# A change to a kernel

A Trainium2 kernel in raw Bass. Each change is traced through the code before it is run; then its result is given, and at the end why.

## The inputs

From the reference program:

~~~python
kernel_name = 'mk_cond_resid_d2_seqx_r2_5f345b'
_drawn_inputs = setup_inputs
def setup_inputs(seed: int=0):
    np.random.seed(seed)
    _w = jnp.asarray
    def _rec_inputs():
        import jax
        import jax.numpy as jnp
        _rk = jax.random.key(seed)
        x = -7.109e-05 + 0.9999 * jax.random.normal(jax.random.fold_in(_rk, 1), (128, 128, 1024), jnp.float32)
        _lenS = 128 - jax.random.randint(jax.random.fold_in(_rk, 7), (128,), 0, max(1, 128 // 4) + 1, jnp.int32)
        _lenS2 = 128 - jax.random.randint(jax.random.fold_in(_rk, 8), (128,), 0, max(1, 128 // 4) + 1, jnp.int32)
        itok_B_1_198 = jax.random.randint(jax.random.fold_in(_rk, 11), (128,), 1, 199, jnp.int32)
        itok_B_0_6 = jax.random.randint(jax.random.fold_in(_rk, 12), (128,), 0, 7, jnp.int32)
        return (x, itok_B_1_198, itok_B_0_6)
    x, itok_B_1_198, itok_B_0_6 = _rec_inputs()
    def _L0_cond_setup():
        import jax, jax.numpy as jnp
        import numpy as np
        B, C, T = (128, 128, 1024)
        S, D = (200, 128)
        key = jax.random.key(seed)
        k1, k2, k3 = jax.random.split(key, 3)
        x = jax.random.normal(k1, (B, C, T), dtype=jnp.float32)
        conditions = jax.random.randint(k2, (B,), 0, S, dtype=jnp.int64)
        weights = jax.random.normal(k3, (S, C, D), dtype=jnp.float32) / jnp.sqrt(jnp.float32(C))
        return {'x': x, 'conditions': conditions, 'weights': weights}
    _L0_cond_all = _L0_cond_setup()
    _L0_cond_in = {k: v for k, v in _L0_cond_all.items() if k in ('weights',)}
    del _L0_cond_all
    def _L1_cond_setup():
        import jax, jax.numpy as jnp
        import numpy as np
        B, T, D_IN, D_OUT = (16, 1024, 1024, 1024)
        N_ADAPTERS, RANK = (8, 16)
        key = jax.random.key(seed)
        k_x, k_w, k_a, k_b, k_s, k_idx = jax.random.split(key, 6)
        x = jax.random.normal(k_x, (B, T, D_IN), dtype=jnp.float32)
        W = jax.random.normal(k_w, (D_OUT, D_IN), dtype=jnp.float32) * (1.0 / np.sqrt(D_IN))
        A = jax.random.normal(k_a, (N_ADAPTERS, RANK, D_IN), dtype=jnp.float32) * 0.02
        Bm = jax.random.normal(k_b, (N_ADAPTERS, D_OUT, RANK), dtype=jnp.float32) * 0.02
        scalings = jnp.ones((N_ADAPTERS,), dtype=jnp.float32)
        adapter_idx = jax.random.randint(k_idx, (B,), 0, N_ADAPTERS, dtype=jnp.int32)
        return {'x': x, 'W': W, 'A': A, 'Bm': Bm, 'scalings': scalings, 'adapter_idx': adapter_idx}
    _L1_cond_all = _L1_cond_setup()
    _L1_cond_in = {k: v for k, v in _L1_cond_all.items() if k in ('W', 'A', 'Bm', 'scalings')}
    del _L1_cond_all
    return {'x': x, 'itok_B_1_198': itok_B_1_198, 'itok_B_0_6': itok_B_0_6, 'L0_cond_weights': _L0_cond_in['weights'], 'L1_cond_W': _L1_cond_in['W'], 'L1_cond_A': _L1_cond_in['A'], 'L1_cond_Bm': _L1_cond_in['Bm'], 'L1_cond_scalings': _L1_cond_in['scalings']}
def setup_inputs(seed=0):
    import zlib
    import numpy as np
    out = dict(_drawn_inputs(seed))
    spreads = {'L1_cond_scalings': (1.0, 0.2)}
    factors = {}
    for name, (base, spread) in spreads.items():
        noise = np.random.default_rng([zlib.crc32(name.encode()), seed]).standard_normal(out[name].shape)
        drawn = base * np.exp(spread * noise) if base else spread * noise
        out[name] = jnp.asarray(drawn.astype(out[name].dtype))
    for name, factor in factors.items():
        out[name] = (out[name] * factor).astype(out[name].dtype)
    return out
~~~

## The kernel

This version passes the check below. Parts that the changes do not touch are left out, as marked.

~~~python
from contextlib import ExitStack
import concourse.bass as bass
from concourse import mybir
F32 = mybir.dt.float32
F32R = mybir.dt.float32r
I32 = mybir.dt.int32
ALU = mybir.AluOpType
AF = mybir.ActivationFunctionType
P = 128
HALF = 512
KH = 4
NPROD = 7
def bass_cond_then_lora(nc: bass.Bass, x_t, cond, adapter, cond_w, w_t, a_t, b_t, scalings, out):
    B, _, K, C = x_t.shape
# ... lines 15 to 18 left out
    NP = B // 2
# ... lines 20 to 22 left out
    QUARTER = HALF // 2
# ... lines 24 to 28 left out
    Z11, Z22, Z12, Z21 = range(4)
    with ExitStack() as ctx:
# ... lines 31 to 34 left out
        def sem(name):
            return ctx.enter_context(nc.semaphore(name))
# ... lines 37 to 40 left out
        x_raw0 = sb("x_raw0", [P, 2, K * C], F32)
        with nc.sbuf_tensor("arena", [P, 9216], F32) as arena:
# ... lines 43 to 54 left out
        z_parts = [sb(f"z_parts{s}", [P, 2, HALF], F32R) for s in range(2)]
# ... lines 56 to 59 left out
        wc_hi = sb("wc_hi", [P, 2, D], F32R)
        wc_lo = sb("wc_lo", [P, 2, D], F32R)
        ident = sb("ident", [P, P], F32)
# ... lines 63 to 67 left out
        B11, B12, B22, B21 = (arena[:, 1024 + 2048 * q:1024 + 2048 * (q + 1)] for q in range(4))
        T1 = T2 = N4 = B11
        T3 = B12
        x_raw = (x_raw0[:, :, :], x_raw1[:, :, :])
        out_sb = [out_a[:, 0, :], out_a[:, 1, :], out_b[:, 0, :], out_b[:, 1, :]]
        def quarter(r, c):
# ... lines 74 to 79 left out
        def y_parts(n):
# ... lines 81 to 84 left out
            home, cols = {S1_: (4, 0), S2_: (4, 1), S3_: (5, 0), S4_: (5, 1)}[n]
            cols = slice(cols * QUARTER, (cols + 1) * QUARTER)
# ... lines 87 to 103 left out
        a_ps = [psum(f"a_ps{s}") for s in range(2)]
        b_ps = psum("b_ps")
        d_ps = psum("d_ps")
        c_ps = psum("c_ps")
        xa_ps = psum("xa_ps")
        out_ps = [psum(f"out_ps{h}") for h in range(2)]
        BANK = (0, 1, 0, 2, 0, 1, 0)
        OPENS = (True, True, False, True, False, False, False)
# ... lines 112 to 117 stand in the diff
        b11_loaded = [sem(f"b11_loaded{k}") for k in range(KH)]
        b21_loaded = [sem(f"b21_loaded{h}") for h in range(2)]
        b12_loaded = sem("b12_loaded")
        b22_loaded = [sem(f"b22_loaded{h}") for h in range(2)]
        b_loaded = sem("b_loaded")
        scal_loaded = sem("scal_loaded")
        b_saved = sem("b_saved")
        stored = [sem(f"stored{c}") for c in range(4)]
        zeros_set = sem("zeros_set")
        ident_ready = sem("ident_ready")
        eye_added = sem("eye_added")
        t_ready = sem("t_ready")
        w_hi_ready = sem("w_hi_ready")
        w_lo_ready = sem("w_lo_ready")
# ... lines 132 to 144 left out
        p2_added = sem("p2_added")
# ... lines 146 to 149 left out
        prod_done = sem("prod_done")
# ... lines 151 to 160 left out
        z_hi_ready = sem("z_hi_ready")
        z_lo_ready = sem("z_lo_ready")
        wc_eye_added = sem("wc_eye_added")
        wc_hi_ready = sem("wc_hi_ready")
        wc_lo_ready = sem("wc_lo_ready")
# ... lines 166 to 171 stand in the diff
            def load_x(p, slot):
                sp.dma_start(x_raw[slot], x_t[bass.ds(2 * p, 2), :, :, :].rearrange("b p k c -> p b (k c)")
                             ).then_inc(x_loaded[slot], 16)
            def pick(idx, n, p):
                return [sp.value_load(idx[0:1, bass.ds(2 * p + j, 1)], min_val=0, max_val=n - 1) for j in range(2)]
# ... lines 177 to 187 left out
            def load_b(adapters, j):
                rows = b_scratch[bass.ds(adapters[j], 1), :, :, j * HALF:j * HALF + O].rearrange("a r v o -> (a r v) o")
                for g in range(4):
                    sp.dma_start(b_sel[j][32 * g:32 * (g + 1), :].bitcast(F32), rows).then_inc(b_sel_loaded[j], 16)
            def held(value):
                return value if isinstance(value, int) else sp.snap(value)
            def store(row, c):
                h = CHUNKS[c][1]
                sp.dma_start(out[bass.ds(row, 1), :, h * HALF:(h + 1) * HALF].rearrange("b c t -> (b c) t"),
                             out_sb[c]).then_inc(stored[c], 16)
            def load_w(dst, k0, n, o0, landed):
                sp.dma_start(dst.rearrange("p (k o) -> p k o", k=n),
                             w_t[k0 * P:(k0 + n) * P, o0:o0 + HALF].rearrange("(k p) o -> p k o", p=P)
                             ).then_inc(landed, 16)
            def load_x0(s):
                j, h = s % 2, s // 2
# ... lines 204 to 209 stand in the diff
            load_x0(1)
            load_x0(2)
            load_x0(3)
            load_w(B21[:, 0:1024], KH, 2, 0, b21_loaded[0])
            load_w(B21[:, 1024:2048], KH + 2, 2, 0, b21_loaded[1])
            sp.dma_start(b_raw, b_t).then_inc(b_loaded, 16)
            sp.dma_start(scal[:, :], scalings).then_inc(scal_loaded, 16)
            sp.wait_ge(idx_loaded, 32)
# ... lines 218 to 221 left out
            load_w(B12, 0, KH, HALF, b12_loaded)
            load_wc(conds)
            for c in range(3):
                for v, ready in enumerate((b_hi_ready, b_lo_ready)):
                    sp.wait_ge(ready, c + 1)
                    sp.dma_start(b_scratch[:, :, v, c * HALF:(c + 1) * HALF].rearrange("a r o -> (a r) o"),
# ... lines 228 to 236 stand in the diff
                    conds, adapters = picks(p + 1)
                if loads_a:
                    adapters2 = pick(adapter_sb, NA, p + 2)
                row, before, before1 = held(2 * p), held(2 * p - 2), held(2 * p - 1)
                sp.wait_ge(out_diag_ready, 2 * p)
                store(before1, Z22)
                if loads_x:
                    if slot == 0:
                        sp.wait_ge(x_lo_ready, 6 * p)
                    else:
                        sp.wait_ge(y_lo_ready, 6 * i)
                    sp.wait_ge(xa_done, p + 1)
# ... lines 249 to 252 left out
                sp.wait_ge(out_cross_ready, 2 * p)
                store(before, Z12)
                store(before1, Z21)
                if loads:
                    sp.wait_ge(wc_lo_ready, p + 1)
                    load_wc(conds)
                    sp.wait_ge(lr12_done, p + 1)
                    load_b(adapters, 0)
                    sp.wait_ge(lr1_done, p + 1)
                    load_b(adapters, 1)
                sp.wait_ge(out_diag_ready, 2 * p + 1)
# ... lines 264 to 266 left out
            sp.wait_ge(wc_lo_ready, 1)
            load_wc(conds)
            sp.wait_ge(lr12_done, 1)
            load_b(adapters, 0)
            sp.wait_ge(lr1_done, 1)
# ... lines 272 to 278 stand in the diff
                step(2 * i, i, 1)
                step(2 * i + 1, i, 0)
            step(NP - 2, NP // 2 - 1, 1, loads_x=False)
            step(NP - 1, NP // 2 - 1, 0, loads_x=False, loads=False)
            sp.wait_ge(out_diag_ready, 2 * NP)
# ... lines 284 to 293 stand in the diff
                bank = (a_ps[slot], b_ps, c_ps)[BANK[s]]
                t = slice(k * C, (k + 1) * C)
                for lhs, v in ((x_hi, 0), (x_hi, 1), (x_lo, 0)):
                    mm = nc.tensor.matmul(bank[:, :], lhs[home[s]][:, t], w_parts[s][:, v, k, :],
                                          start=OPENS[s] and k == 0 and v == 0 and lhs is x_hi,
                                          stop=k == KH - 1 and lhs is x_lo, skip_group_check=True)
# ... lines 300 to 321 left out
            def final(p, c):
                j = CHUNKS[c][0]
                pe.wait_ge(z_lo_ready, 4 * p + c + 1)
                zh, zl = z_parts[c % 2][:, 0, :], z_parts[c % 2][:, 1, :]
                o = out_ps[c % 2][:, :]
                nc.tensor.matmul(o, wc_hi[:, j, :], zh, start=True, stop=False)
                nc.tensor.matmul(o, wc_hi[:, j, :], zl, start=False, stop=False)
                nc.tensor.matmul(o, wc_lo[:, j, :], zh, start=False, stop=True).then_inc(final_done, 1)
# ... lines 330 to 340 left out
            def first_pair():
# ... lines 342 to 372 left out
                for k in range(KH):
                    if k % 2 == 0:
                        pe.wait_ge(w_lo_ready, 7 + k // 2)
# ... lines 376 to 380 left out
                for bank, block in ((d_ps, 1), (b_ps, 0)):
                    for k in range(KH):
                        if k % 2 == 0:
                            pe.wait_ge(w_lo_ready, 9 + k // 2)
# ... lines 385 to 392 left out
                low_rank(a_ps[0], 1, 0)
                low_rank(a_ps[0], 1, 1).then_inc(lr1_done, 1)
            def product(s, p, slot, mid=None, second=False):
                if s == 3:
                    pe.wait_ge(y_lo_ready, 1)
# ... lines 398 to 407 stand in the diff
                    if k == 1 and mid is not None:
                        mid()
            def final_z12(p):
                pe.wait_ge(out_diag_ready, 2 * p - 1)
                final(p - 1, Z12)
# ... lines 413 to 415 left out
            def final_z11(p):
                pe.wait_ge(wc_lo_ready, p + 1)
                pe.wait_ge(out_cross_ready, 2 * p - 1)
                final(p, Z11)
            def final_z22(p):
                pe.wait_ge(out_cross_ready, 2 * p)
                final(p, Z22)
            def pair_1():
# ... lines 424 to 429 stand in the diff
                final(0, Z22)
                pe.wait_ge(z_sum_ready, 3)
                product(1, 1, 0, lambda: final_z12(1), second=True)
                pe.wait_ge(m1_ready, 2)
                product(2, 1, 0, lambda: final_z21(1), second=True)
# ... lines 435 to 446 left out
                low_rank(a_ps[1], 1, 1).then_inc(lr1_done, 1)
# ... lines 448 to 472 left out
            def even_pair(p, i, first=False):
# ... lines 474 to 502 left out
                low_rank(a_ps[0], 1, 1).then_inc(lr1_done, 1)
                product(6, p, 1, lambda: final_z11(p))
                final_z22(p)
            def odd_pair(p, i):
                pe.wait_ge(z_lo_ready, 4 * p - 4)
# ... lines 508 to 511 left out
                pe.wait_ge(p2_added, 4 * i)
# ... lines 513 to 525 left out
                low_rank(a_ps[1], 1, 1).then_inc(lr1_done, 1)
# ... lines 527 to 532 left out
            with pe.Fori(2, NP // 2) as i:
                even_pair(2 * i, i)
                odd_pair(2 * i + 1, i)
# ... lines 536 to 542 stand in the diff
                nc.scalar.copy(w_parts[s][:, 0, :, :].rearrange("p k o -> p (k o)")[:, cols], RIGHT[s][:, cols]
                               ).then_inc(w_hi_ready, 1)
# ... lines 545 to 552 left out
            def x_high(s, p, slot, nth, second=False):
                home = OWN if second else HOME
# ... lines 555 to 561 stand in the diff
                nc.scalar.copy(x_hi[home[s]][:, :], left(s, slot)).then_inc(y_hi_ready if s == 3 else x_hi_ready, 1)
            def y_high(n, p, i):
                act.wait_ge(small_done, 7 * i - 6)
                if n == A12_:
                    act.wait_ge(x_loaded[1], 16 * i)
                elif n == A22_:
                    act.wait_ge(x_loaded[0], 16 * (i + 1))
                    act.wait_ge(small_lo_ready, 4)
                else:
                    act.wait_ge(prod_done, 6 * p - 6)
                    act.wait_ge(y_sum_ready, 4 * i - 4 + {S1_: 1, S2_: 2, S4_: 3, S3_: 4}[n])
                nc.scalar.copy(y_parts(n)[0], y_raw(n)).then_inc(y_hi_ready, 1)
            def small_high(n):
                act.wait_ge(small_sum_ready, n + 1)
# ... lines 576 to 582 stand in the diff
                act.wait_ge(small_lo_ready, 4)
                act.wait_ge(m1_ready, p)
                act.wait_ge(small_done, 7 * i - 3)
                nc.scalar.copy(p2_b[:, QUARTER:HALF], c_ps[:, QUARTER:HALF]).then_inc(p2_copied, 1)
            def keep_p4(i):
                act.wait_ge(small_done, 7 * i + 1)
                nc.scalar.copy(p2_b[:, 0:QUARTER], d_ps[:, QUARTER:HALF]).then_inc(p2_copied, 1)
            def z_high(p, c, bank, first=False):
                if c == Z21 and first:
                    act.wait_ge(lr1_done, 1)
                elif c == Z21:
                    act.wait_ge(prod_done, 6 * p)
                else:
                    act.wait_ge(z_sum_ready, 3 * p + c + 1)
                if first and c in (Z11, Z22):
                    act.wait_ge(b_saved, 96)
                else:
                    act.wait_ge(final_done, 4 * p + c - 1)
                src = (m1, m5, u2, bank)[c]
                nc.scalar.copy(z_parts[c % 2][:, 0, :], src[:, :]).then_inc(z_hi_ready, 1)
            def out_copy(p, c, first=False):
                act.wait_ge(final_done, 4 * p + c + 1)
                if not first:
                    act.wait_ge(stored[c], 16 * p)
# ... lines 607 to 613 stand in the diff
                act.wait_ge(prod_done, 6 * p - 5)
                nc.scalar.copy(m1[:, :], bank[:, :]).then_inc(m1_ready, 1)
            def take_m5(p):
                act.wait_ge(prod_done, 6 * p - 4)
                nc.scalar.copy(m5[:, :], b_ps[:, :]).then_inc(m5_ready, 1)
            def take_u2(p, bank):
                act.wait_ge(prod_done, 6 * p - 3)
                nc.scalar.copy(u2[:, :], bank[:, :]).then_inc(u2_ready, 1)
            def xa_high(p, odd, first=False):
                act.wait_ge(xa_done, p + 1)
                if not first:
                    act.wait_ge(lr1_done, p)
                here = slice(odd * C, (odd + 1) * C)
                nc.scalar.copy(xa_t[0][0:64, :], xa_ps[0:64, here]).then_inc(xa_hi_ready, 1)
                nc.scalar.copy(xa_t[1][64:128, :], xa_ps[64:128, here]).then_inc(xa_hi_ready, 1)
            def wc_high(p, first=False):
                act.wait_ge(wc_eye_added, p + 1)
                if not first:
                    act.wait_ge(final_done, 4 * p)
                nc.scalar.copy(wc_hi[:, :, :], wc_raw[:, :, :]).then_inc(wc_hi_ready, 1)
            def load_b11(k):
                act.dma_start(B11[:, HALF * k:HALF * (k + 1)], w_t[k * P:(k + 1) * P, 0:HALF]
                              ).then_inc(b11_loaded[k], 16)
            def load_b1():
                adapter1 = act.value_load(adapter_sb[0:1, 1:2], min_val=0, max_val=NA - 1)
                act.wait_ge(b_saved, 96)
# ... lines 640 to 645 left out
            act.wait_ge(ident_ready, 1)
# ... lines 647 to 650 left out
            for k in range(KH):
                act.wait_ge(eye_added, k + 1)
# ... lines 653 to 661 left out
            nc.scalar.copy(m5[:, :], a_ps[0][:, :]).then_inc(m5_ready, 1)
# ... lines 663 to 668 left out
            for h in range(2):
                act.wait_ge(eye_added, 6 + 2 * h)
                w_high(5, slice(1024 * h, 1024 * (h + 1)))
            xa_high(0, 0, first=True)
            nc.scalar.copy(m1[:, :], a_ps[1][:, :]).then_inc(m1_ready, 1)
            nc.scalar.copy(u2[:, :], a_ps[1][:, :]).then_inc(u2_ready, 1)
# ... lines 675 to 691 stand in the diff
            x_high(3, 1, 0, 1, second=True)
            xa_high(1, 1)
# ... lines 694 to 716 stand in the diff
            x_high(1, 2, 1, 1)
            z_high(1, Z12, a_ps[1])
            out_copy(1, Z11)
            for n in range(4):
                small_high(n)
            def even_pair(p, i, first=False):
                bank = a_ps[0]
                z_high(p - 1, Z21, a_ps[1])
                out_copy(p - 1, Z22)
                x_high(6, p, 1, i)
                y_high(A12_, p, i)
# ... lines 728 to 735 stand in the diff
                if first:
                    take_m5(p)
                    x_high(5, p, 1, i)
# ... lines 739 to 755 left out
            def odd_pair(p, i, last=False):
# ... lines 757 to 775 left out
                z_high(p, Z12, bank)
            even_pair(2, 1, first=True)
            odd_pair(3, 1)
            with act.Fori(2, NP // 2 - 1) as i:
                even_pair(2 * i, i)
# ... lines 781 to 788 stand in the diff
                dve.wait_ge(w_hi_ready, nth)
                nc.vector.tensor_tensor(w_parts[s][:, 1, :, :].rearrange("p k o -> p (k o)")[:, cols],
                                        RIGHT[s][:, cols],
                                        w_parts[s][:, 0, :, :].rearrange("p k o -> p (k o)")[:, cols].bitcast(F32),
                                        ALU.subtract).then_inc(w_lo_ready, 1)
            def right_sum(dst, first, second):
                nc.vector.tensor_tensor(dst, first, second, ALU.subtract).then_inc(t_ready, 1)
            def x0_low(block):
                j, h = block % 2, block // 2
                dve.wait_ge(x0_hi_ready, block + 1)
                nc.vector.tensor_tensor(x_lo[FIRST[block]][:, :], x_raw0[:, j, h * HALF:(h + 1) * HALF],
                                        x_hi[FIRST[block]][:, :].bitcast(F32), ALU.subtract).then_inc(x0_lo_ready, 1)
            def b_low(c):
                src = x_sum[0][:, :] if c == 2 else b_raw[:, c * HALF:(c + 1) * HALF]
                dve.wait_ge(b_hi_ready, c + 1)
                hi, lo = b_parts(c)
                nc.vector.scalar_tensor_tensor(lo, src, scal[:, 0:1], hi.bitcast(F32), ALU.mult, ALU.subtract
                                               ).then_inc(b_lo_ready, 1)
            def x_low(s, p, slot, second=False):
                home = (OWN if second else HOME)[s]
                if s == 3:
                    dve.wait_ge(y_hi_ready, 1)
                else:
                    dve.wait_ge(x_hi_ready, 6 * p + (PLACE if second else MADE)[s] - 5)
                nc.vector.tensor_tensor(x_lo[home][:, :], left(s, slot), x_hi[home][:, :].bitcast(F32), ALU.subtract
                                        ).then_inc(y_lo_ready if s == 3 else x_lo_ready, 1)
            def y_low(n, i):
                hi, lo = y_parts(n)
                dve.wait_ge(y_hi_ready, 6 * i - 5 + n)
                nc.vector.tensor_tensor(lo, y_raw(n), hi.bitcast(F32), ALU.subtract).then_inc(y_lo_ready, 1)
# ... lines 819 to 823 left out
            def add_p1_p6(i):
                dve.wait_ge(small_done, 7 * i - 2)
                dve.wait_ge(m1_ready, 2 * i + 1)
                nc.vector.tensor_tensor(m1[:, :], d_ps[:, :], m1[:, :], ALU.add).then_inc(p2_added, 1)
                dve.wait_ge(p2_added, 4 * i - 3)
                nc.vector.tensor_tensor(m1[:, QUARTER:HALF], d_ps[:, 0:QUARTER], m1[:, QUARTER:HALF], ALU.add
                                        ).then_inc(p2_added, 1)
            def add_p6(i):
                dve.wait_ge(p2_copied, 2 * i - 1)
                nc.vector.tensor_tensor(p2_b[:, QUARTER:HALF], d_ps[:, QUARTER:HALF], p2_b[:, QUARTER:HALF], ALU.add
                                        ).then_inc(p2_added, 1)
# ... lines 835 to 840 left out
            def sum_m1(p, i):
                dve.wait_ge(prod_done, 6 * p - 5)
                dve.wait_ge(p2_copied, 2 * i)
                dve.wait_ge(p2_added, 4 * i)
                nc.vector.tensor_tensor(m1[:, :], a_ps[1][:, :], p2_b[:, :], ALU.add).then_inc(m1_ready, 1)
            def z_sum(p, c, bank, first=False, i=None):
                if c == Z11:
                    dve.wait_ge(lr11_done, p + 1)
                    dve.wait_ge(m1_ready, p + 1)
                    if i is not None:
                        dve.wait_ge(small_done, 7 * i - 1)
                        dve.wait_ge(p2_added, 4 * i - 2)
                elif c == Z22:
                    if first:
                        dve.wait_ge(lr1_done, 1)
                    else:
                        dve.wait_ge(prod_done, 6 * p - 2)
                    dve.wait_ge(m5_ready, p + 1)
                else:
                    dve.wait_ge(lr12_done, p + 1)
                    dve.wait_ge(u2_ready, p + 1)
                    if not first:
                        dve.wait_ge(prod_done, 6 * p - 1)
                acc, held = ((c_ps, m1), (bank, m5), (b_ps, u2))[c]
                nc.vector.tensor_tensor(held[:, :], acc[:, :], held[:, :], ALU.add).then_inc(z_sum_ready, 1)
            def z_low(p, c, bank):
                dve.wait_ge(z_hi_ready, 4 * p + c + 1)
                if c != Z21:
                    dve.wait_ge(z_sum_ready, 3 * p + c + 1)
                src = (m1, m5, u2, bank)[c]
                nc.vector.tensor_tensor(z_parts[c % 2][:, 1, :], src[:, :], z_parts[c % 2][:, 0, :].bitcast(F32),
                                        ALU.subtract).then_inc(z_lo_ready, 1)
            def xa_low(p, odd):
                for j, (here, there) in enumerate(((slice(0, 64), slice(64, 128)), (slice(64, 128), slice(0, 64)))):
                    dve.wait_ge(xa_hi_ready, 2 * p + j + 1)
# ... lines 876 to 881 stand in the diff
                s1, s2 = x_sum[0][:, :], x_sum[1][:, :]
                first, second = {1: (a21, a22), 2: (s1, a11), 4: (a11, a21), 5: (a12, s2)}[s]
                if s == 1:
# ... lines 885 to 891 stand in the diff
                nc.vector.tensor_tensor(left(s, slot), first, second, ALU.add if s == 1 else ALU.subtract
                                        ).then_inc(sum_ready, 1)
            def small_sum(n):
                dst, first, second = ((T1_, B12_, B11_), (T3_, B22_, B12_), (T2_, B22_, T1_), (N4_, B21_, T2_))[n]
                if n:
                    dve.wait_ge(small_sum_ready, n)
                nc.vector.tensor_tensor(dst, first, second, ALU.subtract).then_inc(small_sum_ready, 1)
# ... lines 899 to 903 left out
            def wc_low(p):
                dve.wait_ge(wc_hi_ready, p + 1)
                nc.vector.tensor_tensor(wc_lo[:, :, :], wc_raw[:, :, :], wc_hi[:, :, :].bitcast(F32), ALU.subtract
                                        ).then_inc(wc_lo_ready, 1)
            def out_copy(p, c):
# ... lines 909 to 919 stand in the diff
            w_low(3, 6, slice(1024, 2048))
# ... lines 921 to 978 stand in the diff
            x_low(1, 2, 1)
            z_low(1, Z12, a_ps[1])
# ... lines 981 to 984 left out
            def even_pair(p, i, first=False):
                bank = a_ps[0]
                z_low(p - 1, Z21, a_ps[1])
                if first:
                    small_low(2)
                    small_low(3)
                y_low(A12_, i)
# ... lines 992 to 1016 stand in the diff
                z_sum(p, Z22, bank)
                z_low(p, Z11, bank)
                add_p1_p7(i)
                z_low(p, Z22, bank)
                x_low(1, p + 1, 0)
                z_sum(p, Z12, bank)
                z_low(p, Z12, bank)
            def odd_pair(p, i, last=False):
# ... lines 1025 to 1044 left out
                z_low(p, Z12, bank)
            even_pair(2, 1, first=True)
            odd_pair(3, 1)
            with dve.Fori(2, NP // 2 - 1) as i:
                even_pair(2 * i, i)
# ... lines 1050 to 1063 stand in the diff
                s1, s2, s3, s4 = (t[:, :] for t in x_sum)
                pool.wait_ge(x_loaded[slot], 16 * (nth + 1))
                pool.wait_ge(sum_ready, 4 * p - 4)
                pool.wait_ge(x_lo_ready, 6 * p - 9)
                nc.gpsimd.tensor_tensor(s1, a21, a22, ALU.add).then_inc(sum_ready, 1)
                pool.wait_ge(sum_ready, 4 * p - 3)
                nc.gpsimd.tensor_tensor(s2, s1, a11, ALU.subtract).then_inc(sum_ready, 1)
                pool.wait_ge(x_lo_ready, 6 * p - 7)
                nc.gpsimd.tensor_tensor(s3, a11, a21, ALU.subtract).then_inc(sum_ready, 1)
                pool.wait_ge(sum_ready, 4 * p - 2)
                pool.wait_ge(x_lo_ready, 6 * p - 6)
                nc.gpsimd.tensor_tensor(s4, a12, s2, ALU.subtract).then_inc(sum_ready, 1)
            def y_sums(i, first=False):
# ... lines 1077 to 1079 left out
                pool.wait_ge(x_loaded[1], 16 * i)
                pool.wait_ge(x_loaded[0], 16 * (i + 1))
# ... lines 1082 to 1086 left out
                nc.gpsimd.tensor_tensor(s1, a21, a22, ALU.add).then_inc(y_sum_ready, 1)
                pool.wait_ge(y_sum_ready, 4 * i - 3)
                nc.gpsimd.tensor_tensor(s2, s1, a11, ALU.subtract).then_inc(y_sum_ready, 1)
                pool.wait_ge(y_sum_ready, 4 * i - 2)
                nc.gpsimd.tensor_tensor(s4, a12, s2, ALU.subtract).then_inc(y_sum_ready, 1)
                nc.gpsimd.tensor_tensor(s3, a11, a21, ALU.subtract).then_inc(y_sum_ready, 1)
# ... lines 1093 to 1097 left out
            def wc_low(p):
                pool.wait_ge(wc_hi_ready, p + 1)
                nc.gpsimd.tensor_tensor(wc_lo[:, :, :], wc_raw[:, :, :], wc_hi[:, :, :].bitcast(F32), ALU.subtract
                                        ).then_inc(wc_lo_ready, 1)
            nc.gpsimd.memset(ident[:, :], 0.0).then_inc(zeros_set, 1)
            pool.wait_ge(zeros_set, 1)
# ... lines 1104 to 1119 stand in the diff
            def odd_pair(p, i):
                left_sums(p + 1, 1, i)
                wc_low(p)
# ... lines 1123 to 1157 left out
~~~

## The check

Each version is built for the chip and then run in the instruction-level simulator with its race detector on. The run must end, and the outputs must be finite and agree with the reference within bounds. A version can fail by a data race, a semaphore race, a deadlock, NaN or inf, wrong values, a read of memory that it has not written, or a refusal by the build. The simulator fills memory that was never written with NaN and refuses most reads of bytes that still belong to an earlier tile.

## Change 1, to the kernel above

~~~diff
--- before.py
+++ after.py
@@ -112,6 +112,7 @@
         idx_loaded = sem("idx_loaded")
         x0_loaded = [sem(f"x0_loaded{s}") for s in range(4)]
         x_loaded = [sem(f"x_loaded{s}") for s in range(2)]
+        x1_loaded = [sem(f"x1_loaded{h}") for h in range(2)]
         wc_loaded = sem("wc_loaded")
         a_loaded = sem("a_loaded")
         b_sel_loaded = [sem(f"b_sel_loaded{j}") for j in range(2)]
@@ -166,6 +167,7 @@
         final_done = sem("final_done")
         out_diag_ready = sem("out_diag_ready")
         out_cross_ready = sem("out_cross_ready")
+        last_ready = [sem(f"last_ready{h}") for h in range(2)]
         block = ctx.enter_context(nc.Block())
         @block.sync
         def _(sp):
@@ -204,6 +206,10 @@
                 sp.dma_start(x_raw0[:, j, h * HALF:(h + 1) * HALF].rearrange("p (b k c) -> p b k c", b=1, k=KH),
                              x_t[j:j + 1, :, h * KH:(h + 1) * KH, :].rearrange("b p k c -> p b k c")
                              ).then_inc(x0_loaded[s], 16)
+            def load_x1(h):
+                sp.dma_start(x_raw0[:, 0:1, h * HALF:(h + 1) * HALF].rearrange("p b (k c) -> p b k c", k=KH),
+                             x_t[2:3, :, h * KH:(h + 1) * KH, :].rearrange("b p k c -> p b k c")
+                             ).then_inc(x1_loaded[h], 16)
             load_x0(0)
             sp.dma_start(adapter_sb[:, :], adapter).then_inc(idx_loaded, 16)
             sp.dma_start(cond_sb[:, :], cond).then_inc(idx_loaded, 16)
@@ -228,9 +234,12 @@
                                  b_parts(c)[v].bitcast(F32)).then_inc(b_saved, 16)
             sp.wait_ge(x0_lo_ready, 4)
             sp.wait_ge(xa_done, 1)
-            load_x(1, 0)
+            load_x1(0)
             sp.wait_ge(b_saved, 96)
             load_b(adapters, 0)
+            sp.dma_start(x_raw0[:, 1:2, :], x_t[3:4, :, :, :].rearrange("b p k c -> p b (k c)")
+                         ).then_inc(x_loaded[0], 16)
+            load_x1(1)
             def step(p, i, slot, loads_x=True, loads=True):
                 loads_a = loads and slot == 0
                 if loads:
@@ -272,7 +281,7 @@
             load_b(adapters, 1)
             sp.wait_ge(out_diag_ready, 1)
             store(0, Z11)
-            sp.wait_ge(t_ready, 4)
+            sp.wait_ge(t_ready, 6)
             load_x(2, 1)
             step(1, 0, 0)
             with sp.Fori(1, NP // 2 - 1) as i:
@@ -284,10 +293,11 @@
             store(B - 1, Z22)
             sp.wait_ge(out_cross_ready, 2 * NP - 1)
             store(B - 2, Z12)
-            sp.wait_ge(out_cross_ready, 2 * NP)
-            store(B - 1, Z21)
+            sp.wait_ge(last_ready[0], 1)
+            sp.dma_start(out[B - 1:B, :, 0:QUARTER].rearrange("b c t -> (b c) t"), out_sb[Z21][:, 0:QUARTER]
+                         ).then_inc(stored[Z21], 16)
             for c in range(4):
-                sp.wait_ge(stored[c], 16 * NP)
+                sp.wait_ge(stored[c], 16 * (NP + 1 if c == Z21 else NP))
         @block.tensor
         def _(pe):
             def product_step(s, slot, k, home):
@@ -398,10 +408,10 @@
                 else:
                     pe.wait_ge(x_lo_ready, 6 * p + (PLACE if second else MADE)[s] - 5)
                 if second:
-                    pe.wait_ge(w_lo_ready, {2: 11, 4: 12, 6: 13}.get(s, 10))
+                    pe.wait_ge(w_lo_ready, {2: 11, 4: 13, 6: 15}.get(s, 10))
                 for k in range(KH):
-                    if second and s == 6 and k == 2:
-                        pe.wait_ge(w_lo_ready, 14)
+                    if second and k == 2 and s in (2, 4, 6):
+                        pe.wait_ge(w_lo_ready, {2: 12, 4: 14, 6: 16}[s])
                     mm = product_step(s, 1 - slot, k, OWN if second else HOME)
                     if k == KH - 1:
                         mm.then_inc(small_done if s == 3 else prod_done, 1)
@@ -424,6 +434,8 @@
                 product(0, 1, 0, second=True)
                 pe.wait_ge(a_loaded, 64)
                 pe.wait_ge(x_loaded[0], 16)
+                for h in range(2):
+                    pe.wait_ge(x1_loaded[h], 16)
                 xa_product(1, 0, 1)
                 pe.wait_ge(wc_lo_ready, 1)
                 final(0, Z11)
@@ -536,7 +548,14 @@
             pe.wait_ge(out_diag_ready, 2 * NP - 1)
             final(NP - 1, Z12)
             pe.wait_ge(out_diag_ready, 2 * NP)
-            final(NP - 1, Z21)
+            for h, bank in enumerate((out_ps[1], d_ps)):
+                pe.wait_ge(z_lo_ready, 4 * NP + h)
+                cols = slice(h * QUARTER, (h + 1) * QUARTER)
+                zh, zl = z_parts[1][:, 0, cols], z_parts[1][:, 1, cols]
+                nc.tensor.matmul(bank[:, 0:QUARTER], wc_hi[:, 1, :], zh, start=True, stop=False)
+                nc.tensor.matmul(bank[:, 0:QUARTER], wc_hi[:, 1, :], zl, start=False, stop=False)
+                nc.tensor.matmul(bank[:, 0:QUARTER], wc_lo[:, 1, :], zh, start=False, stop=True
+                                 ).then_inc(final_done, 1)
         @block.scalar
         def _(act):
             def w_high(s, cols=slice(0, 2048)):
@@ -555,7 +574,9 @@
                 if not second:
                     act.wait_ge(prod_done, {0: 6 * p - 8, 1: 6 * p - 7, 2: 6 * p - 9, 4: 6 * p - 5, 5: 6 * p - 4,
                                             6: 6 * p - 6}[s])
-                if s in (0, 3, 6):
+                if second and s in (0, 3):
+                    act.wait_ge(x1_loaded[s // 3], 16)
+                elif s in (0, 3, 6):
                     act.wait_ge(x_loaded[slot], 16 * nth)
                 else:
                     act.wait_ge(sum_ready, 4 * p + {1: -3, 2: -2, 4: -1, 5: 0}[s])
@@ -576,7 +597,7 @@
                 if n == 0:
                     act.wait_ge(small_done, 1)
                 else:
-                    act.wait_ge(w_lo_ready, 14)
+                    act.wait_ge(w_lo_ready, 16)
                 raw, parts = SMALL_RIGHT[n]
                 nc.scalar.copy(parts[:, 0, :, :], raw).then_inc(small_hi_ready, 1)
             def keep_p5(p, i):
@@ -607,7 +628,7 @@
                 elif c in (Z11, Z22):
                     act.wait_ge(b_lo_ready, 3)
                 else:
-                    act.wait_ge(w_lo_ready, 12)
+                    act.wait_ge(w_lo_ready, 14)
                 nc.scalar.copy(out_sb[c], out_ps[c % 2][:, :]
                                ).then_inc(out_diag_ready if c in (Z11, Z22) else out_cross_ready, 1)
             def take_m1(p, bank):
@@ -675,17 +696,17 @@
             for h in range(2):
                 act.wait_ge(t_ready, h + 1)
                 w_high(1, slice(1024 * h, 1024 * (h + 1)))
+            x_high(0, 1, 0, 1, second=True)
             act.wait_ge(idx_loaded, 32)
             load_b1()
             wc_high(0, first=True)
-            x_high(0, 1, 0, 1, second=True)
-            x_high(1, 1, 0, 1, second=True)
-            act.wait_ge(t_ready, 3)
-            w_high(2)
-            act.wait_ge(b_saved, 96)
-            x_high(2, 1, 0, 1, second=True)
+            for h in range(2):
+                act.wait_ge(t_ready, 3 + h)
+                w_high(2, slice(1024 * h, 1024 * (h + 1)))
             z_high(0, Z11, None, first=True)
             z_high(0, Z22, None, first=True)
+            x_high(1, 1, 0, 1, second=True)
+            x_high(2, 1, 0, 1, second=True)
             act.wait_ge(z_lo_ready, 1)
             take_m1(1, a_ps[1])
             act.wait_ge(first_done, 3)
@@ -694,23 +715,24 @@
             z_high(0, Z12, None, first=True)
             out_copy(0, Z11, first=True)
             z_high(0, Z21, a_ps[0], first=True)
+            act.wait_ge(t_ready, 5)
+            w_high(4, slice(0, 1024))
             out_copy(0, Z22, first=True)
-            act.wait_ge(t_ready, 4)
-            w_high(4)
+            act.wait_ge(t_ready, 6)
+            w_high(4, slice(1024, 2048))
             take_m5(1)
             act.wait_ge(first_done, 6)
             x_high(4, 1, 0, 1, second=True)
             x_high(5, 1, 0, 1, second=True)
             wc_high(1)
             take_u2(1, a_ps[1])
-            act.wait_ge(t_ready, 5)
-            w_high(6, slice(0, 1024))
-            act.wait_ge(t_ready, 6)
-            w_high(6, slice(1024, 2048))
+            for h in range(2):
+                act.wait_ge(t_ready, 7 + h)
+                w_high(6, slice(1024 * h, 1024 * (h + 1)))
             x_high(6, 1, 0, 1, second=True)
+            z_high(1, Z11, a_ps[1])
             out_copy(0, Z12, first=True)
             out_copy(0, Z21, first=True)
-            z_high(1, Z11, a_ps[1])
             z_high(1, Z22, a_ps[1])
             x_high(2, 2, 1, 1)
             x_high(0, 2, 1, 1)
@@ -728,8 +750,12 @@
                 y_high(S1_, p, i)
                 y_high(S2_, p, i)
                 take_m1(p, bank)
-                x_high(4, p, 1, i)
-                xa_high(p, 0)
+                if first:
+                    xa_high(p, 0)
+                    x_high(4, p, 1, i)
+                else:
+                    x_high(4, p, 1, i)
+                    xa_high(p, 0)
                 y_high(S4_, p, i)
                 y_high(S3_, p, i)
                 y_high(A22_, p, i)
@@ -781,8 +807,19 @@
                 odd_pair(2 * i + 1, i)
             even_pair(NP - 2, NP // 2 - 1)
             odd_pair(NP - 1, NP // 2 - 1, last=True)
-            z_high(NP - 1, Z21, a_ps[1])
+            act.wait_ge(prod_done, 6 * NP)
+            act.wait_ge(final_done, 4 * NP - 2)
+            for h in range(2):
+                cols = slice(h * QUARTER, (h + 1) * QUARTER)
+                nc.scalar.copy(z_parts[1][:, 0, cols], a_ps[1][:, cols]).then_inc(z_hi_ready, 1)
             out_copy(NP - 1, Z22)
+            out_copy(NP - 1, Z12)
+            act.wait_ge(final_done, 4 * NP + 1)
+            act.wait_ge(stored[Z21], 16 * (NP - 1))
+            nc.scalar.copy(out_sb[Z21][:, QUARTER:HALF], d_ps[:, 0:QUARTER]).then_inc(last_ready[1], 1)
+            act.wait_ge(last_ready[1], 1)
+            act.dma_start(out[B - 1:B, :, QUARTER:HALF].rearrange("b c t -> (b c) t"),
+                          out_sb[Z21][:, QUARTER:HALF]).then_inc(stored[Z21], 16)
         @block.vector
         def _(dve):
             def w_low(s, nth, cols=slice(0, 2048)):
@@ -876,6 +913,10 @@
                     nc.vector.tensor_tensor(xa_t[j][there, :], xa_ps[here, odd * C:(odd + 1) * C],
                                             xa_t[j][here, :].bitcast(F32),
                                             ALU.subtract).then_inc(xa_lo_ready, 1)
+            def add_eye(quarter, k, landed):
+                eye = quarter[:, k * HALF + k * P:k * HALF + (k + 1) * P]
+                dve.wait_ge(landed, 16)
+                nc.vector.tensor_tensor(eye, eye, ident[:, :], ALU.add).then_inc(eye_added, 1)
             def left_sum(s, p, slot):
                 a11, a12 = x_raw[slot][:, 0, 0:HALF], x_raw[slot][:, 0, HALF:2 * HALF]
                 a21, a22 = x_raw[slot][:, 1, 0:HALF], x_raw[slot][:, 1, HALF:2 * HALF]
@@ -885,7 +926,9 @@
                     dve.wait_ge(x_loaded[slot], 16)
                     if p == 1:
                         dve.wait_ge(b_lo_ready, 3)
-                elif s in (2, 5):
+                if p == 1 and s != 1:
+                    dve.wait_ge(x1_loaded[s // 5], 16)
+                if s in (2, 5):
                     dve.wait_ge(sum_ready, 4 * p - (3 if s == 2 else 2))
                 if p == 2:
                     dve.wait_ge(x_lo_ready, PLACE[s] + 1)
@@ -909,11 +952,17 @@
                 dve.wait_ge(final_done, 4 * p + c + 1)
                 dve.wait_ge(stored[c], 16 * p)
                 nc.vector.tensor_copy(out_sb[c], out_ps[c % 2][:, :]).then_inc(out_cross_ready, 1)
+            dve.wait_ge(ident_ready, 1)
+            add_eye(B11, 0, b11_loaded[0])
             x0_low(0)
-            for k in range(KH):
-                w_low(0, k + 1, slice(512 * k, 512 * (k + 1)))
-                if k == 1:
-                    x0_low(1)
+            add_eye(B11, 1, b11_loaded[1])
+            w_low(0, 1, slice(0, 512))
+            add_eye(B11, 2, b11_loaded[2])
+            w_low(0, 2, slice(512, 1024))
+            x0_low(1)
+            add_eye(B11, 3, b11_loaded[3])
+            w_low(0, 3, slice(1024, 1536))
+            w_low(0, 4, slice(1536, 2048))
             x0_low(2)
             x0_low(3)
             w_low(3, 5, slice(0, 1024))
@@ -921,58 +970,67 @@
             dve.wait_ge(b_loaded, 16)
             nc.vector.tensor_tensor(x_sum[0][:, :], b_raw[:, 0:HALF], b_raw[:, HALF:2 * HALF], ALU.subtract
                                     ).then_inc(b_diff, 1)
-            for c in range(3):
-                b_low(c)
+            b_low(0)
+            b_low(1)
+            for k in range(2):
+                add_eye(B22, k, b22_loaded[0])
+            b_low(2)
+            for k in range(2, KH):
+                add_eye(B22, k, b22_loaded[1])
             w_low(5, 7, slice(0, 1024))
             w_low(5, 8, slice(1024, 2048))
             xa_low(0, 0)
+            halves = (slice(0, 1024), slice(1024, 2048))
             dve.wait_ge(b12_loaded, 16)
-            for h in range(2):
-                cols = slice(1024 * h, 1024 * (h + 1))
+            for cols in halves:
                 right_sum(T1[:, cols], B12[:, cols], B11[:, cols])
-            for h in range(2):
-                w_low(1, 9 + h, slice(1024 * h, 1024 * (h + 1)))
-            dve.wait_ge(t_ready, 2)
-            dve.wait_ge(w_lo_ready, 10)
-            right_sum(T2, B22, T1)
+            for h, cols in enumerate(halves):
+                w_low(1, 9 + h, cols)
             wc_eye(0)
-            left_sum(1, 1, 0)
+            for h, cols in enumerate(halves):
+                dve.wait_ge(t_ready, 1 + h)
+                dve.wait_ge(w_lo_ready, 9 + h)
+                right_sum(T2[:, cols], B22[:, cols], T1[:, cols])
+            wc_low(0)
             x_low(0, 1, 0, second=True)
-            left_sum(2, 1, 0)
-            wc_low(0)
-            x_low(1, 1, 0, second=True)
+            for h, cols in enumerate(halves):
+                w_low(2, 11 + h, cols)
             z_sum(0, Z11, None, first=True)
             z_sum(0, Z22, d_ps, first=True)
+            left_sum(1, 1, 0)
             z_sum(0, Z12, None, first=True)
-            left_sum(4, 1, 0)
+            left_sum(2, 1, 0)
             z_low(0, Z11, None)
             z_low(0, Z22, None)
+            x_low(1, 1, 0, second=True)
+            right_sum(T3[:, 0:1024], B22[:, 0:1024], B12[:, 0:1024])
+            z_low(0, Z12, None)
+            x_low(2, 1, 0, second=True)
+            right_sum(T3[:, 1024:2048], B22[:, 1024:2048], B12[:, 1024:2048])
+            x_low(3, 1, 0, second=True)
+            z_low(0, Z21, a_ps[0])
+            w_low(4, 13, halves[0])
+            left_sum(4, 1, 0)
+            w_low(4, 14, halves[1])
             left_sum(5, 1, 0)
-            w_low(2, 11)
-            z_low(0, Z12, None)
-            z_low(0, Z21, a_ps[0])
-            x_low(2, 1, 0, second=True)
-            right_sum(T3, B22, B12)
-            x_low(3, 1, 0, second=True)
+            xa_low(1, 1)
+            x_low(4, 1, 0, second=True)
             wc_eye(1)
-            xa_low(1, 1)
-            w_low(4, 12)
-            x_low(4, 1, 0, second=True)
-            dve.wait_ge(t_ready, 3)
-            dve.wait_ge(w_lo_ready, 11)
-            right_sum(N4[:, 0:1024], B21[:, 0:1024], T2[:, 0:1024])
+            for h, cols in enumerate(halves):
+                dve.wait_ge(t_ready, 3 + h)
+                dve.wait_ge(w_lo_ready, 11 + h)
+                right_sum(N4[:, cols], B21[:, cols], T2[:, cols])
             x_low(5, 1, 0, second=True)
-            right_sum(N4[:, 1024:2048], B21[:, 1024:2048], T2[:, 1024:2048])
             z_sum(1, Z11, a_ps[1])
-            w_low(6, 13, slice(0, 1024))
+            w_low(6, 15, halves[0])
             x_low(6, 1, 0, second=True)
+            wc_low(1)
             z_sum(1, Z22, a_ps[1])
-            wc_low(1)
-            w_low(6, 14, slice(1024, 2048))
+            z_low(1, Z11, a_ps[1])
+            w_low(6, 16, halves[1])
+            z_low(1, Z22, a_ps[1])
             left_sum(1, 2, 1)
-            z_low(1, Z11, a_ps[1])
             left_sum(2, 2, 1)
-            z_low(1, Z22, a_ps[1])
             z_sum(1, Z12, a_ps[1])
             x_low(2, 2, 1)
             x_low(0, 2, 1)
@@ -992,25 +1050,21 @@
                 y_low(S1_, i)
                 y_low(S2_, i)
                 if first:
+                    xa_low(p, 0)
                     left_sum(4, p, 1)
                     left_sum(5, p, 1)
                 x_low(6, p, 1)
                 out_copy(p - 1, Z12)
                 x_low(4, p, 1)
-                xa_low(p, 0)
+                if not first:
+                    xa_low(p, 0)
                 y_low(S4_, i)
                 y_low(S3_, i)
                 y_low(A22_, i)
-                if first:
-                    out_copy(p - 1, Z21)
-                    x_low(5, p, 1)
-                    add_p1_p6(i)
-                    add_p6(i)
-                else:
-                    add_p1_p6(i)
-                    add_p6(i)
-                    out_copy(p - 1, Z21)
-                    x_low(5, p, 1)
+                add_p1_p6(i)
+                add_p6(i)
+                out_copy(p - 1, Z21)
+                x_low(5, p, 1)
                 x_low(2, p + 1, 0)
                 x_low(0, p + 1, 0)
                 z_sum(p, Z11, bank, i=i)
@@ -1050,14 +1104,16 @@
                 odd_pair(2 * i + 1, i)
             even_pair(NP - 2, NP // 2 - 1)
             odd_pair(NP - 1, NP // 2 - 1, last=True)
-            z_low(NP - 1, Z21, a_ps[1])
-            out_copy(NP - 1, Z12)
-            out_copy(NP - 1, Z21)
+            for h in range(2):
+                cols = slice(h * QUARTER, (h + 1) * QUARTER)
+                dve.wait_ge(z_hi_ready, 4 * NP + h)
+                nc.vector.tensor_tensor(z_parts[1][:, 1, cols], a_ps[1][:, cols], z_parts[1][:, 0, cols].bitcast(F32),
+                                        ALU.subtract).then_inc(z_lo_ready, 1)
+            dve.wait_ge(final_done, 4 * NP)
+            dve.wait_ge(stored[Z21], 16 * (NP - 1))
+            nc.vector.tensor_copy(out_sb[Z21][:, 0:QUARTER], out_ps[1][:, 0:QUARTER]).then_inc(last_ready[0], 1)
         @block.gpsimd
         def _(pool):
-            def add_eye(quarter, k):
-                eye = quarter[:, k * HALF + k * P:k * HALF + (k + 1) * P]
-                nc.gpsimd.tensor_tensor(eye, eye, ident[:, :], ALU.add).then_inc(eye_added, 1)
             def left_sums(p, slot, nth):
                 a11, a12 = x_raw[slot][:, 0, 0:HALF], x_raw[slot][:, 0, HALF:2 * HALF]
                 a21, a22 = x_raw[slot][:, 1, 0:HALF], x_raw[slot][:, 1, HALF:2 * HALF]
@@ -1104,16 +1160,11 @@
             nc.gpsimd.affine_select(out=ident[:, :], in_=ident[:, :], compare_op=ALU.not_equal, fill=1.0, base=0,
                                     pattern=[[-1, P]], channel_multiplier=1).then_inc(ident_ready, 1)
             pool.wait_ge(ident_ready, 1)
-            for k in range(KH):
-                pool.wait_ge(b11_loaded[k], 16)
-                add_eye(B11, k)
-            for k in range(KH):
-                if k % 2 == 0:
-                    pool.wait_ge(b22_loaded[k // 2], 16)
-                add_eye(B22, k)
             wc_eye(2)
             def even_pair(p, i, first=False):
                 y_sums(i, first)
+                if first:
+                    pool.wait_ge(p2_added, 3)
                 left_sums(p + 1, 0, i)
                 wc_low(p)
                 wc_eye(p + 1)
~~~

### Trace

1. The hunks in order.
- Semaphores: `x1_loaded[2]` and `last_ready[2]` are new.
- SP: `load_x1(h)` is added. `load_x(1, 0)` becomes `load_x1(0)`, a DMA of batch 3 on `x_loaded[0]`, and `load_x1(1)`. `load_x(2, 1)` waits `t_ready` 6. The last Z21 store is cut in half.
- PE: `w_lo_ready` constants, `x1_loaded` before `xa_product(1, 0, 1)`, and a last Z21 in two halves over `out_ps[1]` and `d_ps`.
- ACT: start-up order, constants 14 and 16, `xa_high` before `x_high(4)` in the first even pair, split tail, last Z12 copy, one DMA.
- DVE: `add_eye` arrives, T2 and T3 are halved, start-up reordered, the first pair's P6 order unified, tail split.
- Pool: `add_eye` leaves, `p2_added` 3 is waited once.

2. Who writes `x_raw0` for pair 1? `load_x1(0)` fills row 0 columns 0:512, `load_x1(1)` row 0 columns 512:1024, and the plain DMA row 1. `left_sum(1)` reads a21 and a22 and waits `x_loaded[slot], 16`. s=2 and s=4 read a11 and wait `x1_loaded[0]` (2//5 = 4//5 = 0). s=5 reads a12 and waits `x1_loaded[1]`. `x_high` 0 and 3 wait `x1_loaded[s // 3]`; 6 waits `x_loaded[0]`. PE waits all three. The old contents are protected by `x0_lo_ready, 4` and `xa_done, 1`. Closed.

3. `x_high(0, ...)` now precedes `load_b1()`, which holds `act.wait_ge(b_saved, 96)`. Could `b_parts(2)` share `x_hi[OWN[0]]`? Both definitions are left out. The removed explicit `b_saved` wait stood before `x_high(2)`; that copy still follows `load_b1()`. Left as a small doubt.

4. Counts of `w_hi_ready`/`w_lo_ready`: s=0 gives 1-4, s=3 5-6, s=5 7-8, s=1 9-10, s=2 11-12, s=4 13-14, s=6 15-16. PE waits 11/13/15 and, at k=2 (column 1024), 12/14/16. `small_high` waits 16, `out_copy` 14. `t_ready`: T1 1-2, T2 3-4, T3 5-6, N4 7-8. SP's 6 means T3 finished, as 4 did before. All agree.

5. In-place sums. T2 overwrites T1 by halves after `w_lo_ready, 9 + h`, and that subtraction follows ACT's copy. N4 overwrites T2 after `w_lo_ready, 11 + h`. T3 overwrites B12 after DVE's own waits for `t_ready, 1 + h` ahead of T2, which cover its reader T1. T2's read of B22 follows `w_low(5)`, whose `w_hi_ready` 7 and 8 follow `eye_added` 6 and 8. No read is left unordered.

6. Does DVE `add_eye` make a cycle? DVE runs eye 1, `x0_low(0)`, eye 2, `w_low` 1, eye 3, `w_low` 2, `x0_low(1)`, eye 4. ACT's copy k needs eye k+1, so `w_low` 1 and 2 are served. The place of the second x0 copy on ACT is left out; it blocks only if it follows copy k=3. The old DVE order has it about k=1. B22's eyes need `b22_loaded`; `b_low(2)` needs no eye of B22. Likely free.

7. Start-up chain. ACT `x_high(0)` needs `x1_loaded[0]`, issued after `xa_done, 1`, which `xa_high(0, 0)` has already met. `wc_high(0)` needs `wc_eye(0)`, ahead of T2. `w_high(2)` needs `t_ready` 3 and 4. The z copies need sums 1 and 2, then `x_high(1)` and `x_high(2)` need `sum_ready` 1 and 2, which DVE makes before it waits on any of those outputs. `z_high(0, Z12)` needs `final_done` 1, hence `z_lo_ready` 1, and `z_low(0, Z11)` stands ahead of `z_low(0, Z12)`. `z_low(0, Z21)` needs `final_done` 2, from `z_low(0, Z22)`, already done. `wc_high(1)` needs `final_done` 4 and `wc_eye(1)`; neither needs a later ACT result. `w_low(6, 16)` follows `z_low(1, Z11)`, while `z_high(1, Z11)` needs sum 4 and `final_done` 3. No cycle in the printed part.

8. First even pair: DVE now runs `add_p1_p6(1)` (`small_done` 5, `m1_ready` 3) and `add_p6` before `x_low(5, 2, 1)`. Could PE need product 5 first? PE's `first` branch is left out. ACT's printed first branch takes m5 and makes x_hi 5 early, and neither waits on x_lo 5. Pool waits `p2_added` 3 after `y_sums`, before pair 3's sums; DVE's operations up to 3 read none of these. `xa_low(2, 0)` ahead of `left_sum(4)` needs `xa_high`, now ahead of `x_high(4)` on ACT, so these two moves match.

9. Tail counts. Before it `z_hi` and `z_lo` stand at 4·NP−1, so the halves reach 4·NP and 4·NP+1; DVE and PE wait `4 * NP + h`. PE's finals give `final_done` 4·NP and 4·NP+1, waited by DVE and ACT. `out_ps[1]` was released by `out_diag_ready, 2 * NP`. `d_ps` was last read by work ahead of DVE's last `z_low`, with `keep_p4` ordered through `p2_copied`. ACT's Z12 copy brings `out_cross_ready` to 2·NP−1, after PE had required DVE's 2·NP−2 for Z22.

10. Tail stores. `stored[Z21]` holds NP−1 earlier stores, and both writers wait for 16·(NP−1). SP's half and ACT's half bring it to 16·(NP+1), which SP awaits. SP's half follows `last_ready[0]`; ACT waits its own `last_ready[1]`. SP's extra increment can only come once the count is 16·(NP−1), so ACT's wait keeps its meaning. Columns 0:256 and 256:512, `wc_hi[:, 1, :]` and row B−1 match Z21.

11. PSUM in the tail. ACT copies `a_ps[1][:, 0:256]`, then `a_ps[1][:, 256:512]` with no wait, while DVE, released by the first copy, reads `a_ps[1][:, 0:256]`. The two reads can overlap in one bank and the same quadrants. "PSUM — Partial Sum Buffer" in the Trainium skill says two engines at once on one bank and quadrant collide, reads against reads included. The bytes have no writer, so an ordinary race detector finds nothing; whether the simulator reports a bank collision between two reads, the Trainium skill does not say. Elsewhere the tail separates PE's write from DVE's read through `d_ps`. This is the strongest suspicion, and it stays open.

12. Operands: the new `add_eye` is DVE over SBUF. The tail subtract has one PSUM input. `d_ps[:, 0:256]` fits a bank. The batch 3 DMA keeps `load_x`'s form, and `load_x1` follows that of `load_x0`. These are legal.

13. Weighing. No certain fault is found in counts, data order or addresses. First among the doubts is the same-bank double read of `a_ps[1]` (B), then the hidden PE order in the first even pair and ACT's x0 copy (D), then the b_parts home (B). The riskiest new data access, pair 1's a12 in `x_raw0`, is closed by `dve.wait_ge(x1_loaded[s // 5], 16)`. The forecast is a pass, with a real reserve for B.

Verdict before the run: it passes the check (chance of passing: 69 in 100).

### Result

The version deadlocked.

~~~text
DeadlockException: Deadlock detected!
simulate(): machine quiescent with 7 timeline(s) still parked — deadlock:
  The program has branches, so an instruction said to be still to come may never run.
  Core 0: ACT is stuck at I-2493 (EventSemaphore, just before kernel.py:814): prod_done (Sem153) is 378 and must be >= 384. Everything found on this core that adds to it has run; PE I-1815 (Matmult, kernel.py:307) is the last in program order.
  Core 0: DVE is stuck at I-3165 (TensorTensor, kernel.py:1110): z_hi_ready (Sem164) is 255 and must be >= 256. ACT I-2494 (TensorCopy, kernel.py:814) would add 1, but comes 1 instruction after I-2493, where ACT is stuck; 1 more instruction would add to it.
  Core 0: SP is stuck at I-737 (DMACopy, kernel.py:198): out_diag_ready (Sem170) is 127 and must be >= 128. ACT I-2498 (TensorCopy, kernel.py:632) would add 1, but comes 4 instructions after I-2493, where ACT is stuck.
  Core 0: PL is stuck at I-3374 (EventSemaphore, just after kernel.py:1156): barrier_Pool_Activation_PE_DVE_SP_gather (Sem96) is 0 and must be >= 4. ACT I-3365 (Drain, just after kernel.py:821) would add 1, but comes 11 instructions after I-2493, where ACT is stuck; 3 more instructions would add to it.
  Core 0: PE is stuck at I-1824 (EventSemaphore, just before kernel.py:555): out_diag_ready (Sem170) is 127 and must be >= 128. ACT I-2498 (TensorCopy, kernel.py:632) would add 1, but comes 4 instructions after I-2493, where ACT is stuck.
~~~

## Trying a fix

ACT is parked at `act.wait_ge(prod_done, 6 * NP)`. `B` is 128, so `NP` is 64 and the wait asks for 384. The message gives 378 with nothing left to add, which is 6 * 63: the counted products belong to pairs 1 to 63, six each. The old `z_high(NP - 1, Z21, a_ps[1])` waited `6 * p` with `p = NP - 1`, hence 378. The change unrolled that call and wrote `NP` for `p`. ACT therefore never makes z_hi 256 for DVE nor `out_diag_ready` 128 for SP and PE, and Pool waits at the closing barrier. The repair must restore the count `6 * (NP - 1)`, which still covers the last product. The neighbouring `final_done, 4 * NP - 2` and the `4 * NP + h` waits were recounted and are right.

~~~diff
--- before.py
+++ after.py
@@ -808,5 +808,5 @@
             even_pair(NP - 2, NP // 2 - 1)
             odd_pair(NP - 1, NP // 2 - 1, last=True)
-            act.wait_ge(prod_done, 6 * NP)
+            act.wait_ge(prod_done, 6 * (NP - 1))
             act.wait_ge(final_done, 4 * NP - 2)
             for h in range(2):
~~~

The wait becomes 378, the value already reached, so ACT makes both z_hi halves and `out_copy(NP - 1, Z22)` follows. The tail counts then close: z_lo and `final_done` reach 257, `out_cross_ready` 127, and `stored[Z21]` 16 * 65. The patch adds no ordering risk, since the old call used this count. What the deadlock hid is the rest of the tail, chiefly ACT and DVE reading `a_ps[1]` together, and the final values. A pass is likely. Chance of passing: 88 in 100.

The patched version failed with a data race.

~~~text
PsumBankConflict: PSUM bank conflict (core 0): DVE READ(a_ps1) and the earlier Activation READ(a_ps1) both use PSUM bank 1, partitions 0-31, and nothing orders them: the earlier instruction is Activation instruction #1402 and engine DVE is only synchronized with Activation instructions through #1401. Two engines may not access one 2048-byte PSUM bank within the same 32-partition quadrant at the same time, reads included and whether or not their bytes overlap (here partitions 0-127 on Activation and 0-127 on DVE): the bank is one single-ported RAM per partition and the hardware does not arbitrate. On trn2 the NEFF runs to completion and NRT reports TRAINIUM_NC_ERROR_TYPE_PSUM_COLLISION (NRT_EXEC_COMPLETED_WITH_ERR, code 1004), a colliding read can return corrupted data and a colliding Activation or DVE write is mostly dropped; measured for every pairing of a PE write, an Activation read or write and a DVE read or write in one block, clean across quadrants and across banks. Order the two with a semaphore wait, or put them on different banks. (neuron-cc's scheduler fences such pairs, in
~~~

### A second try, on top of the first

The first fault is gone: ACT now passes `prod_done` and the run reaches the collision it hid, the doubt of step 11. The message puts Activation's #1402 and DVE's read on the bank of `a_ps1`, with DVE synchronised only through #1401. In the tail these fit ACT's two copies out of `a_ps[1]`: `dve.wait_ge(z_hi_ready, 4 * NP + h)` at h = 0 asks for 256, which the first copy supplies, while the second still reads the bank. Different columns do not help, as both use one bank and the same quadrants. DVE's first subtract must wait for both copies, count `4 * NP + 1`. Making ACT wait for DVE between its copies would also order them, but would need a further pair of waits. The message is cut after the neuron-cc remark.

~~~diff
--- before.py
+++ after.py
@@ -1107,5 +1107,5 @@
             for h in range(2):
                 cols = slice(h * QUARTER, (h + 1) * QUARTER)
-                dve.wait_ge(z_hi_ready, 4 * NP + h)
+                dve.wait_ge(z_hi_ready, 4 * NP + 1)
                 nc.vector.tensor_tensor(z_parts[1][:, 1, cols], a_ps[1][:, cols], z_parts[1][:, 0, cols].bitcast(F32),
                                         ALU.subtract).then_inc(z_lo_ready, 1)
~~~

ACT makes its two copies with no wait between them, so 257 is always reached and no cycle arises. Both DVE subtracts then follow both ACT reads of `a_ps[1]`, and the split of z_lo, PE's finals and stores stays. Later, PE's writes and the reads of `out_ps[1]` and `d_ps` are ordered by `out_diag_ready`, z_lo and `final_done`. What remains is an unseen conflict or a wrong value further on in the tail. Chance of passing: 89 in 100.

The patched version passed the check.

The patched version passed, so both waits hold in the simulator; it was not run on a chip. The two patches together cure both faults and keep the halves, giving up only DVE's first subtraction beside ACT's second copy. The first try called the `4 * NP + h` waits right: their counts were, but DVE's order was not. The second wanted "a further pair of waits"; one, `act.wait_ge(z_lo_ready, 4 * NP)` between the copies, would do.

## Why change 1 failed

A wait is met only if the program makes enough increments; the code and the first message decide that. A chip would hang at `act.wait_ge(prod_done, 6 * NP)` too, since nothing left adds to `prod_done`.

The second fault falls under the rule of the Trainium skill's PSUM page: two engines may not use one bank and quadrant at once, two reads included, whatever the columns. One whole copy and its one increment had protected `a_ps[1]`, because DVE's subtraction waited for that increment.

The trace in hindsight. Step 9 was incomplete. It recounted `z_hi_ready`, `z_lo_ready` and `final_done` in the tail rightly, but never took up `act.wait_ge(prod_done, 6 * NP)`, and step 13 then wrongly found no certain fault in the counts and forecast a pass. The printed code settles it: the replaced `z_high` waits `6 * p` at p = NP - 1, and `take_m1` waits `6 * p - 5`, so pair 1's first product is number 1 and pair NP - 1 ends at 6 * NP - 6.

Step 11's doubt was a separate and real fault. The deadlock stopped ACT before its copies, so the first run could not show it; the run of the first try did, and the check does report two reads of one bank.

To carry over. When a helper call is written out by hand in a tail, put the call's arguments into each of its waits and compare every constant, here 6 * (NP - 1), with the total number of increments the kernel makes. When one copy out of a PSUM bank is split, order every piece against each access that another engine makes to the same bank and quadrant: let that engine wait for the last piece, or let the two engines take turns through waits.
